# A change to a kernel

A Trainium2 kernel in raw Bass. Each change is traced through the code before it is run; then its result is given, and at the end why.

## The inputs

The reference program's inputs, by name, type and shape:

~~~text
x: float32 [8, 64, 512]
ctx_1024: float32 [8, 1601, 256]
L0_xattn_Wq: float32 [512, 2048]
L0_xattn_Wk: float32 [256, 2048]
L0_xattn_Wv: float32 [256, 2048]
L0_xattn_Wo: float32 [2048, 512]
L0_xattn_gq: float32 [128]
L0_xattn_gk: float32 [128]
L0_attn_w_attn: float32 [512, 1536]
L0_attn_b_attn: float32 [1536]
L0_attn_w_proj: float32 [512, 512]
L0_attn_b_proj: float32 [512]
L0_ffn_w_gate_up: float32 [4096, 512]
L0_ffn_w_proj: float32 [512, 2048]
~~~

## The kernel

This version passes the check below. Parts that the changes do not touch are left out, as marked.

~~~python
import itertools
from contextlib import ExitStack
import concourse.bass as bass
import numpy as np
from concourse import mybir
F32 = mybir.dt.float32
F32R = mybir.dt.float32r
BF16 = mybir.dt.bfloat16
ALU = mybir.AluOpType
ACT = mybir.ActivationFunctionType
AX_X = mybir.AxisListType.X
P = 128
BANK = 512
# ... lines 14 to 24 left out
def products(pe, dst, l_hi, l_lo, r_hi, r_lo, first, last):
    pe.matmul(dst, l_hi, r_hi, start=first, stop=False)
# ... lines 27 to 30 left out
def perceiver_block(nc, x, ctx, ctxT, wq, wk, wkT, wv, wo, gq, gk, w_attn, b_qk, b_v, w_proj, b_proj,
                    wguT, wpT, out):
    B, TQ, DM = x.shape
# ... lines 34 to 39 left out
    KC = CD // P
    HQ = H * TQ
    GH = BANK // HD
    NG = H // GH
# ... lines 44 to 54 left out
    with ExitStack() as whole:
# ... lines 56 to 58 left out
        def bank(i, n=1):
            return ps[:, i * BANK:(i + n) * BANK]
# ... lines 61 to 114 left out
        PART = 8
        LAST = (B - 1) * TT
# ... lines 117 to 149 left out
        run_sum = work.take("run_sum", [P, HQ])
        sum_at = work.at
        col_sum = work.take("col_sum", [P, HQ])
        recip = work.take("recip", [P, HQ])
# ... lines 154 to 288 left out
        summed, sum_spread, sum_guessed, sum_refined = (
            sem("summed"), sem("sum_spread"), sem("sum_guessed"), sem("sum_refined"))
        av_mm, evacuated, pc_stored = sem("av_mm"), sem("evacuated"), sem("pc_stored")
# ... lines 292 to 330 left out
        def evacuations(b, part=None):
            if part is not None:
                return KC * b + part + 1
            return KC * (b + 1) if b < B - 1 else KC * b + NG
# ... lines 335 to 386 left out
        S_BANK, AV_BANK, PART_AV_BANK, PART_SUM_BANK, O_BANK = 2, 4, 0, 6, 4
# ... lines 388 to 396 left out
        width = GH * TQ
        def pe_program(pe):
# ... lines 399 to 412 left out
            def fold(g, c):
# ... lines 414 to 417 left out
                half = slice(c * P, (c + 1) * P)
                for h in range(GH):
                    fold_free(pe, folds)
                    products(pe, bank(F_BANKS[folds % 3]), wkT_hi[:, h, half], wkT_lo[:, h, half],
# ... lines 422 to 424 left out
            def key_bank(s, g):
                kb, cols, i = keys_bank(s, g), slice(g * BANK, (g + 1) * BANK), s % 4
# ... lines 427 to 431 left out
                for k in range(KC):
                    done = products(pe, bank(kb), cT_hi[:, i, k], cT_lo[:, i, k],
                                    wk_hi[:, k, cols], wk_lo[:, k, cols], k == 0, k == KC - 1)
                done.then_inc(keys_mm, 1)
                free[kb] = (k_squared, NG * s + g + 1)
            for n in range(NQT + 3):
                g, m = divmod(n, MT)
                if n < NQT:
                    cols = slice(m * P, (m + 1) * P)
# ... lines 441 to 446 left out
                    for k in range(KD):
# ... lines 448 to 451 left out
                        done = products(pe, bank(Q_BANKS[n % 3]), xT_hi[:, k, cols], xT_lo[:, k, cols],
# ... lines 453 to 477 left out
            def scores(s, half):
                b, t, n = tiles[s]
                i, hh = s % 4, slice(half * BANK, (half + 1) * BANK)
                if half == 0:
# ... lines 482 to 487 left out
                for k in range(KC):
                    done = products(pe, bank(S_BANK + half), cT_hi[:, i, k], cT_lo[:, i, k],
                                    fq_hi[:, b % 2, k, hh], fq_lo[:, b % 2, k, hh], k == 0, k == KC - 1)
                if half == 1:
                    done.then_inc(scores_mm, 1)
            def denominators(v):
# ... lines 494 to 500 left out
                for half in range(2):
                    hh, dst = slice(half * BANK, (half + 1) * BANK), bank(PART_SUM_BANK + half)
                    if v == N - 1:
                        pe.matmul(dst, ones[:], run_sum_hi[:, hh], start=False, stop=False)
                        pe.matmul(dst, ones[:], run_sum_lo[:, hh], start=False, stop=False)
                    pe.matmul(dst, ones[0:n], hi[:, hh], start=v == LAST + PART, stop=False)
                    done = pe.matmul(dst, ones[0:n], lo[:, hh], start=False, stop=v == N - 1)
# ... lines 508 to 510 left out
            def weighted_context(v, c2):
# ... lines 512 to 517 left out
                if t == 0 and b > 0:
                    pe.wait_ge(evacuated, evacuations(b - 1, c2))
# ... lines 520 to 525 left out
                first = AV_BANK if v < LAST + PART else PART_AV_BANK
                cc = slice(c2 * P, (c2 + 1) * P)
                c_hi, c_lo = context_split(v)
                hi, lo = numerators(v)
                for half in range(2):
                    hh = slice(half * BANK, (half + 1) * BANK)
                    done = products(pe, bank(first + c2 * 2 + half), c_hi[:, cc], c_lo[:, cc], hi[:, hh], lo[:, hh], t == 0 or v == LAST + PART,
# ... lines 533 to 536 left out
            def last_context():
# ... lines 538 to 543 left out
                for half in range(2):
                    hh = slice(half * BANK, (half + 1) * BANK)
                    for c2 in range(KC):
                        cc = slice(c2 * P, (c2 + 1) * P)
                        done = products(pe, bank(PART_AV_BANK + c2 * 2 + half), c_hi[:, cc], c_lo[:, cc], hi[:, hh],
                                        lo[:, hh], False, True)
                    done.then_inc(av_mm, 1)
            BEHIND_BANK = {0: ((), (), (), ()), 2: ((), (), (0,), (1,)), 4: ((), (0,), (1, 2), (3,))}
            for s in range(N):
                context = [(u - 1, c2) for u in steps[s] if u > 0 for c2 in range(KC)]
                behind = BEHIND_BANK[len(context)] if s < N - 1 else ((0,), (1,), (), ())
                for g in range(NG):
# ... lines 556 to 559 left out
                            fold(NG - 1, c)
                    if s == 2 and g % 2 == 0:
                        for half in range(2):
                            scores(g // 2, half)
                    if g < 2 and s > 2:
                        scores(s - 1, g)
                    if g == 3 and s in piece_at:
                        ternary_groups(s, piece_at[s])
                    for v, c2 in [context[i] for i in behind[g]]:
                        weighted_context(v, c2)
            for half in range(2):
                scores(N - 1, half)
            for v in range(HELD - 1, N - 1):
                for c2 in range(KC):
                    weighted_context(v, c2)
            last_context()
            def value(head, b0, b1):
                i, bk = head % NH3, value_bank(head)
                pe.wait_ge(wv_lo_done, head + 1)
                pe.wait_ge(pc_lo_done, heads_low(head) - (1 if b1 < B else 0))
                if head == 0:
                    pe.wait_ge(part_steps, KC + 2)
                elif head < 3:
                    pe.wait_ge(part_steps, KC + 2 + 2 * KC * head)
                else:
                    pe.wait_ge(oT_lo_done, head - 1)
                for k in range(KC):
                    sums_hi, sums_lo = (pc[:, b0:b1].rearrange("p b q -> p (b q)") for pc in (pc_hi[i][:, k], pc_lo[:, i, k]))
                    done = products(pe, bank(bk)[:, b0 * TQ:b1 * TQ], wv_hi[:, i, k], wv_lo[:, i, k], sums_hi, sums_lo,
                                    k == 0, k == KC - 1)
                if b1 == B:
                    done.then_inc(value_mm, 1)
            def value_output(m, heads):
# ... lines 593 to 600 stand in the diff
                if heads[-1] == H - 1:
                    done.then_inc(o_done, 1)
                elif len(heads) == 1 and m == MT - 1:
                    done.then_inc(wo_mm, 1)
            value(0, 0, B - 1)
            value(0, B - 1, B)
            value(1, 0, B)
            for head in range(H - NH3):
                for m in range(MT):
                    value_output(m, [head])
                for h in (2,) if head == 0 else (3, 4) if head == 1 else (head + 3,):
                    value(h, 0, B)
            for m in range(2):
                value_output(m, (13, 14))
                value_output(m, (15,))
            value_output(2, (13, 14, 15))
            def y_turn(m):
                pe.wait_ge(ln_norm, MT + m + 1)
                if m >= 2:
                    pe.wait_ge(ln_lo, MT + m - 1)
                for k in range(KD):
                    t = pe.transpose(bank(2 + m % 2)[:, k * P:(k + 1) * P], normed[:, m % 2, k * P:(k + 1) * P],
                                     ident[:])
                t.then_inc(ln_turned, 1)
            def qk_chunk(m0, j):
                n, jj, i = j // PW, j % PW, QK_CHUNKS.index((m0, j))
                ws, toks = slice(jj * P, (jj + 1) * P), slice(m0 * P, (m0 + 2) * P)
                if j == 0:
                    pe.wait_ge(ln_lo, MT + m0 + 2)
                    pe.wait_ge(wa_lo_done, 2 * KD)
                if i < 2:
                    pe.wait_ge(oT_lo_done, H - i)
                elif i < 4:
# ... lines 634 to 644 left out
            def values(m, parts):
                bk = 6 + m % 2
                cols = slice(m * P, (m + 1) * P)
# ... lines 648 to 654 left out
                for k in parts:
                    done = products(pe, bank(bk), yT_hi[:, k, cols], yT_lo[:, k, cols], wa2_hi[:, k], wa2_lo[:, k],
# ... lines 657 to 659 left out
            def causal_scores(m):
# ... lines 661 to 665 left out
                for j in range(HPB):
                    for r in range(4):
                        rows = slice(r * SD, (r + 1) * SD)
                        for half in range(2):
                            tk = slice(m * P + half * TQ, m * P + (half + 1) * TQ)
                            dst = ps[half * TQ:(half + 1) * TQ, r * BANK + j * TQ:r * BANK + (j + 1) * TQ]
# ... lines 672 to 699 left out
            def output(m, parts):
                cols = slice(m * P, (m + 1) * P)
# ... lines 702 to 710 left out
                for k in parts:
                    done = products(pe, bank(OUT_BANKS[m % 2]), aT_hi[:, k, cols], aT_lo[:, k, cols],
# ... lines 713 to 777 left out
            def gate_or_up(f, up, m0, m1):
                bk, blk = (UP_BANKS if up else GATE_BANKS)[f % 2], 3 * (f // 4) + up
                ws, toks = slice(f % 4 * P, (f % 4 + 1) * P), slice(m0 * P, m1 * P)
# ... lines 781 to 806 left out
            def down(f):
# ... lines 808 to 810 left out
                for m in range(MT):
                    cols = slice(m * P, (m + 1) * P)
# ... lines 813 to 818 left out
                    pe.matmul(dst, hT_hi[:, f % 2, cols], w, start=f == 0, stop=False)
                    done = pe.matmul(dst, hT_lo[:, f % 2, cols], w, start=False, stop=f == FT - 1)
# ... lines 821 to 836 left out
            for m in range(MT):
                cols = slice(m * P, (m + 1) * P)
                pe.matmul(bank(7)[:, m:m + 1], sq_sum[:, cols], ones_col[:], start=True, stop=False)
                done = pe.matmul(bank(7)[:, m:m + 1], h_sq[:, (FT - 1) % 2, cols], ones_col[:], start=False, stop=True)
            done.then_inc(ssq_mm, 1)
            down(FT - 1)
        def dve_program(dve):
            def stats(m, first, r):
                i = r * MT + m
                dve.wait_ge(*first)
# ... lines 847 to 851 left out
            def norm(m, dst, r):
                dve.wait_ge(ln_rstd, r * MT + m + 1)
                dve.tensor_scalar(dst, resid[:, m, :], stat[:, m, 6:7], stat[:, m, 7:8],
                                  ALU.subtract, ALU.mult).then_inc(ln_norm, 1)
            def low_turned(m, bk, hi, lo, r):
                cols = slice(m * P, (m + 1) * P)
                dve.wait_ge(ln_hi, r * MT + m + 1)
                low_part(dve, lo[:, :, cols], bank(bk).rearrange("p (k t) -> p k t", k=KD),
                         hi[:, :, cols]).then_inc(ln_lo, 1)
# ... lines 861 to 863 left out
            def low_wkT(g, c):
                half = slice(c * P, (c + 1) * P)
                dve.wait_ge(wkT_hi_done, KC * g + c + 1)
                low_part(dve, wkT_lo[:, :, half], wkT_raw[:, g % 2, :, half],
                         wkT_hi[:, :, half]).then_inc(wkT_lo_done, 1)
            def low_wk(i):
                k, cols = i // NG, slice(i % NG * BANK, (i % NG + 1) * BANK)
                dve.wait_ge(wk_hi_done, i + 1)
                low_part(dve, wk_lo[:, k, cols], wk_raw[:, i % 2], wk_hi[:, k, cols]).then_inc(wk_lo_done, 1)
# ... lines 873 to 899 left out
            for n in range(NQT + 3):
                g, m = divmod(n, MT)
                if n >= 3:
# ... lines 903 to 905 left out
                    cols = slice(mi * P, (mi + 1) * P)
                    dve.scalar_tensor_tensor(
                        out=qT_lo[:, gi % 2, :, cols], in0=bank(T_BANKS[i % 2]).rearrange("p (h t) -> p h t", h=GH),
                        scalar=gain[:, 0:1], in1=qT_hi[:, gi % 2, :, cols].bitcast(F32),
                        op0=ALU.mult, op1=ALU.subtract).then_inc(qT_lo_done, 1)
# ... lines 911 to 914 left out
                if 1 <= n < NQT + 1:
# ... lines 916 to 919 left out
                    dve.tensor_tensor(
                        q_n[:, i % 2].rearrange("p (h d) -> p h d", h=GH),
                        bank(Q_BANKS[i % 3]).rearrange("p (h d) -> p h d", h=GH),
                        q_rstd[:, i].unsqueeze(2).broadcast_to([P, GH, HD]), ALU.mult).then_inc(q_normed, 1)
                if n < NQT:
# ... lines 925 to 929 left out
                    dve.tensor_scalar(r, r, 1.0 / HD, LN_EPS, ALU.mult, ALU.add).then_inc(q_var, 1)
                if n == 1:
# ... lines 932 to 936 left out
                    dve.scalar_tensor_tensor(out=gain[:], in0=gain[:], scalar=float(HD) ** -0.5, in1=gk_col[:],
                                             op0=ALU.mult, op1=ALU.mult).then_inc(gain_done, 1)
# ... lines 939 to 961 left out
            def key_mean(s):
# ... lines 963 to 968 left out
                dve.tensor_scalar(k_mean[0:n, i], k_sum[0:n, i], 1.0 / HD, LN_EPS,
                                  ALU.mult, ALU.add).then_inc(k_var, 1)
            def key_refine(s):
# ... lines 972 to 974 left out
                dve.tensor_tensor(w, y, y, ALU.mult).then_inc(k_refined, 1)
                dve.wait_ge(k_refined, 3 * s + 1)
                dve.scalar_tensor_tensor(out=w, in0=w, scalar=-0.5, in1=k_mean[0:n, i],
                                         op0=ALU.mult, op1=ALU.mult).then_inc(k_refined, 1)
                dve.wait_ge(k_refined, 3 * s + 2)
                dve.scalar_tensor_tensor(out=y, in0=w, scalar=1.5, in1=y,
                                         op0=ALU.add, op1=ALU.mult).then_inc(k_refined, 1)
            def scale_scores(s):
# ... lines 983 to 988 left out
                dve.tensor_tensor(
                    ring_slot(s).rearrange("p (h q) -> p h q", h=H),
                    bank(S_BANK, 2)[0:n].rearrange("p (h q) -> p h q", h=H),
                    k_rstd[0:n, s % 2].unsqueeze(2).broadcast_to([n, H, TQ]), ALU.mult).then_inc(scaled, 1)
# ... lines 993 to 1019 left out
            def rescale_sums():
                dve.wait_ge(part_steps, 2)
                dve.wait_ge(summed, sum_count(LAST + PART - 1))
                dve.tensor_tensor(run_sum[:], run_sum[:], col_max[:], ALU.mult).then_inc(sum_split, 1)
            def rescale_context(c2):
                dve.wait_ge(part_steps, 2)
                dve.wait_ge(pc_stored, 16 * (B - 1))
                dve.wait_ge(av_mm, KC * (LAST + PART - 1) + c2 + 1)
                dve.tensor_tensor(pc_out[:, c2], bank(AV_BANK + 2 * c2, 2), col_max[:], ALU.mult).then_inc(part_steps, 1)
            def numerator_lo(u):
                dve.wait_ge(p_hi_done, u + 1)
                hi, lo = numerators(u)
                low_part(dve, lo, ring_slot(u), hi).then_inc(p_lo_done, 1)
            def track_sum(u):
                b, t, n = tiles[u]
                if t == 0:
                    return
                dve.wait_ge(exped, u + 1)
                if t == 1:
                    if b == 0:
                        dve.wait_ge(consts, 9)
                    else:
                        dve.wait_ge(sum_spread, b)
                    dve.tensor_tensor(run_sum[0:n], ring_slot(u - 1), ring_slot(u), ALU.add).then_inc(summed, 1)
                else:
                    dve.wait_ge(summed, sum_count(u - 1))
                    dve.tensor_tensor(run_sum[0:n], run_sum[0:n], ring_slot(u), ALU.add).then_inc(summed, 1)
            def sum_lo():
                dve.wait_ge(sum_split, 2)
                low_part(dve, run_sum_lo[:], run_sum[:], run_sum_hi[:]).then_inc(sum_split, 1)
            def sum_refine(b):
                dve.wait_ge(sum_guessed, 2 * (b + 1))
                dve.wait_ge(pc_stored, 16 * b)
                dve.tensor_tensor(pc_out[:, 0], col_sum[:], recip[:], ALU.mult).then_inc(sum_refined, 1)
                dve.wait_ge(sum_refined, 2 * b + 1)
# ... lines 1055 to 1068 stand in the diff
                for c2 in range(KC):
                    dve.wait_ge(av_mm, KC * b * TT + KC * (TT - 1) + c2 + 1)
                    dve.tensor_tensor(pc_out[:, c2], bank(AV_BANK + 2 * c2, 2), recip[:], ALU.mult).then_inc(evacuated, 1)
            def last_heads(g):
                cols = slice(g * width, (g + 1) * width)
                return cols, pc_raw[g][:, B - 1] if g < 2 else pc_out[:, :, cols]
            def add_parts(g):
                cols, dst = last_heads(g)
                dve.wait_ge(av_mm, KC * (N - 1) + g // 2 + 1)
                for c2 in range(KC):
                    part = bank(PART_AV_BANK + 2 * c2 + g // 2)[:, g % 2 * width:(g % 2 + 1) * width]
                    dve.tensor_tensor(dst[:, c2], part, pc_out[:, c2, cols], ALU.add).then_inc(part_steps, 1)
            def divide_parts(g):
                cols, dst = last_heads(g)
                dve.wait_ge(part_steps, KC + 2 + KC * (g + 1))
                dve.tensor_tensor(dst, dst, recip[:, cols].unsqueeze(1).broadcast_to([P, KC, width]),
                                  ALU.mult).then_inc(evacuated, 1)
            def ternary_scale(i):
                dve.wait_ge(w_groups, i + 1)
                dve.tensor_scalar(w_scale[:], bank(S_BANK), 1.0 / GROUP, 1e-8, ALU.mult, ALU.max).then_inc(w_steps, 1)
            def ternary_round(i):
                first = 5 * i
                dve.wait_ge(w_steps, first + 1)
                if i > 0:
                    dve.wait_ge(w_out_done, i)
                dve.scalar_tensor_tensor(out=w_q[:], in0=w_scale[:], scalar=257.0 / 512.0, in1=w_abs[:],
                                         op0=ALU.mult, op1=ALU.is_lt).then_inc(w_steps, 1)
                dve.wait_ge(w_steps, first + 2)
                dve.tensor_tensor(w_q[:], w_q[:], w_scale[:], ALU.mult).then_inc(w_steps, 1)
                dve.wait_ge(w_steps, first + 3)
                dve.tensor_tensor(w_q[:], w_q[:], w_abs[:], ALU.subtract).then_inc(w_steps, 1)
                dve.wait_ge(w_steps, first + 4)
                dve.tensor_tensor(w_q[:], w_q[:], w_abs[:], ALU.add).then_inc(w_steps, 1)
                dve.wait_ge(w_steps, first + 5)
# ... lines 1103 to 1105 left out
                dve.tensor_tensor(w_out[:], w_q[:], w_sgn[:], ALU.mult).then_inc(w_out_done, 1)
# ... lines 1107 to 1112 left out
            for s in range(N):
                slots = steps[s]
                first, last = slots[:1], slots[-1:]
# ... lines 1116 to 1118 left out
                if s == 1:
# ... lines 1120 to 1124 left out
                    dve.tensor_scalar(ones[:], ident[:], 0.0, 1.0, ALU.mult, ALU.add).then_inc(ones_done, 1)
                for u in first:
# ... lines 1127 to 1141 left out
                for u in first:
                    track_sum(u)
                    if u == HELD - 1:
                        track_sum(HELD)
                for u in slots[1:]:
                    low_cn(u - 1)
                    numerator_lo(u - 1)
                if s > 0:
                    scale_scores(s - 1)
                    track_max(s - 1)
                if s + 2 < N and tiles[s][1] > 0:
                    low_cT(s + 2)
                for u in slots[1:]:
                    track_sum(u)
                if s in piece_at:
                    ternary_scale(piece_at[s])
                if tiles[s][0] + 1 < B and tiles[s][1] in FQ_STEPS:
                    low_fq(tiles[s][0] + 1, FQ_STEPS.index(tiles[s][1]))
                if s in piece_at:
                    ternary_round(piece_at[s])
                if s + 2 < N and tiles[s][1] == 0:
                    low_cT(s + 2)
                for u in slots:
                    if u > 0 and tiles[u - 1][1] == TT - 1:
                        sum_refine(tiles[u - 1][0])
                if s == N - 1:
                    numerator_lo(HELD - 1)
                    numerator_lo(HELD)
                key_mean(s)
                for u in last if s < N - 2 else (HELD - 2, HELD - 1) if s == N - 2 else (HELD, HELD + 1):
                    low_cn(u)
                if s in EARLY_CN:
                    low_cn(EARLY_CN[s])
            key_refine(N - 1)
            scale_scores(N - 1)
            track_max(N - 1)
            second = LAST + PART
# ... lines 1179 to 1196 stand in the diff
            subtract_max(second + 4)
            numerator_lo(second + 3)
            low_cn(second + 3)
            low_cn(second + 4)
            sum_lo()
            numerator_lo(second + 4)
            rescale_context(0)
            low_head_weights(0)
            low_head_weights(1)
            def low_pc(head):
                g, h, i = head // GH, head % GH, head % NH3
                qs = slice(h * TQ, (h + 1) * TQ)
                for k in range(KC):
                    dve.wait_ge(pc_hi_done, heads_low(head) - KC + k + 1)
                    low_part(dve, pc_lo[:, i, k], pc_raw[g % 2][:, :, k, qs], pc_hi[i][:, k]).then_inc(pc_lo_done, 1)
            def low_pc_early(head):
                qs = slice(head * TQ, (head + 1) * TQ)
                for k in range(KC):
                    dve.wait_ge(pc_hi_done, KC * head + k + 1)
                    low_part(dve, pc_lo[:, head, k, 0:B - 1], pc_raw[0][:, 0:B - 1, k, qs],
                             pc_hi[head][:, k, 0:B - 1]).then_inc(pc_lo_done, 1)
            def low_pc_last(head):
                qs = slice(head * TQ, (head + 1) * TQ)
                dve.wait_ge(pc_hi_done, 2 * KC + head + 1)
                low_part(dve, pc_lo[:, head, :, B - 1], pc_raw[0][:, B - 1, :, qs],
                         pc_hi[head][:, :, B - 1]).then_inc(pc_lo_done, 1)
            def low_wa(n, k):
                i = [(0, 0), (1, 0), (0, 1), (1, 1), (0, 2), (1, 2), (0, 3), (1, 3)].index((n, k)) \
                    if n < 2 else n * KD + k
                dve.wait_ge(wa_hi_done, i + 1)
                hi, lo = wa_split[n]
                low_part(dve, lo[:, k], wa_raw[n][:, k], hi[:, k]).then_inc(wa_lo_done, 1)
            low_pc_early(0)
            last_refine(0)
            add_parts(0)
            divide_parts(0)
            add_parts(1)
            low_pc_last(0)
            low_pc_early(1)
            low_pc_last(1)
            add_parts(2)
            add_parts(3)
            for head in range(H):
                dve.wait_ge(oT_hi_done, head + 1)
# ... lines 1241 to 1252 stand in the diff
                    for n in range(2 if head < H - 1 else 1):
                        low_wa(n, head - 3 * GH)
            def add_value_output(m):
                dve.wait_ge(o_done, m + 1)
                dve.tensor_tensor(resid[:, m, :], resid[:, m, :], bank(O_BANK + m), ALU.add).then_inc(x1_done, 1)
            def y_stats(m):
                stats(m, (x1_done, m + 1), 1)
            def y_normalise(m):
                if m >= 2:
                    dve.wait_ge(ln_turned, MT + m - 1)
                norm(m, normed[:, m % 2, :], 1)
            def value_bias(m):
                dve.wait_ge(v_mm, m + 1)
                if m == 0:
                    dve.wait_ge(bias_in[1], 16)
                dve.tensor_tensor(v_nat[:, m], bank(6 + m % 2), bias_v[:], ALU.add).then_inc(v_biased, 1)
            def causal_shifted(m):
                i = m % 2
                dve.wait_ge(causal_mm, m + 1)
                if m == 0:
                    dve.wait_ge(mask_done, 1)
                if m >= 2:
                    dve.wait_ge(diag_top, m - 1)
                    dve.wait_ge(diag_low, m - 1)
                for r in range(4):
                    dve.scalar_tensor_tensor(
                        out=sc[:, i].rearrange("p (j r) k -> p r j k", r=4)[:, r],
                        in0=bank(r)[:, 0:HPB * TQ].rearrange("p (j k) -> p j k", j=HPB),
                        scalar=float(SD) ** -0.5,
                        in1=mask[:].unsqueeze(1).broadcast_to([P, HPB, TQ]),
                        op0=ALU.mult, op1=ALU.add).then_inc(causal_scaled, 1)
                dve.wait_ge(causal_scaled, 4 * (m + 1))
                dve.tensor_reduce(row_max[:, i], sc[:, i], AX_X, ALU.max).then_inc(causal_max, 1)
                dve.wait_ge(causal_max, m + 1)
                if m in BY_HEADS:
                    dve.tensor_scalar(row_max[:, i], row_max[:, i], -1.0, None, ALU.mult).then_inc(causal_shift, 1)
# ... lines 1289 to 1291 left out
            def causal_probs(m):
                i, hp = m % 2, slice(0, TQ)
# ... lines 1294 to 1303 left out
                dve.tensor_tensor(p_diag[hp, i, :, hp], sc[hp, i], row_scale[hp, i].unsqueeze(2).broadcast_to(
                    [TQ, SH, TQ]), ALU.mult).then_inc(diag_top, 1)
            def low_aT(m):
                cols = slice(m * P, (m + 1) * P)
                dve.wait_ge(aT_hi_done, m + 1)
                low_part(dve, aT_lo[:, :, cols], bank(A_BANKS[m % 2]).rearrange("p (k t) -> p k t", k=KD),
                         aT_hi[:, :, cols]).then_inc(aT_lo_done, 1)
# ... lines 1311 to 1378 left out
            for f in range(FT):
# ... lines 1380 to 1384 left out
                dve.tensor_tensor(hT[:, i], silu[:, i], bank(UP_BANKS[i]), ALU.mult).then_inc(h_done, 1)
# ... lines 1386 to 1394 left out
            dve.tensor_scalar(h_rstd[:], bank(7)[:, 0:MT], 1.0 / FF, FFN_EPS, ALU.mult, ALU.add).then_inc(h_var, 1)
            dve.wait_ge(h_rstd_done, 1)
            for m in range(MT):
                dve.wait_ge(down_mm, FT - 1 + m + 1)
                dve.scalar_tensor_tensor(out=y_out[:, m], in0=bank(2 + m), scalar=h_rstd[:, m:m + 1],
                                         in1=resid[:, m, :], op0=ALU.mult, op1=ALU.add).then_inc(y_done, 1)
        def act_program(act):
# ... lines 1402 to 1413 left out
            def high_wkT(g, c):
                half = slice(c * P, (c + 1) * P)
# ... lines 1416 to 1419 left out
                act.copy(wkT_hi[:, :, half], wkT_raw[:, g % 2, :, half]).then_inc(wkT_hi_done, 1)
            def high_wk(i):
                k, cols = i // NG, slice(i % NG * BANK, (i % NG + 1) * BANK)
                act.wait_ge(wk_in[i % 2], 16 * (i // 2 + 1))
                act.copy(wk_hi[:, k, cols], wk_raw[:, i % 2]).then_inc(wk_hi_done, 1)
# ... lines 1425 to 1433 left out
            def fold_copies(g, c, n):
# ... lines 1435 to 1448 left out
                first = c * HQ + g * GH * TQ
                act.dma_start(qk_dram[1:B, :, first:first + GH * TQ].rearrange("b p n -> p b n"),
# ... lines 1451 to 1547 left out
            def sum_hi():
                act.wait_ge(sum_split, 1)
                act.wait_ge(sum_refined, 2 * (B - 1))
                act.wait_ge(evacuated, evacuations(B - 2))
                act.copy(run_sum_hi[:], run_sum[:]).then_inc(sum_split, 1)
            def sum_log(b):
                act.wait_ge(sum_spread, b + 1)
                if b > 0:
                    act.wait_ge(evacuated, evacuations(b - 1))
                act.activation(recip[:], col_sum[:], ACT.Ln).then_inc(sum_guessed, 1)
            def sum_guess(b):
                act.wait_ge(sum_guessed, 2 * b + 1)
                act.activation(recip[:], recip[:], ACT.Exp, scale=-1.0).then_inc(sum_guessed, 1)
            def last_guess(half):
                first, hh = 2 * (B - 1) + 2 * half, slice(half * BANK, (half + 1) * BANK)
                act.wait_ge(sum_spread, B + half)
                act.activation(recip[:, hh], bank(PART_SUM_BANK + half), ACT.Ln).then_inc(sum_guessed, 1)
                act.wait_ge(sum_guessed, first + 1)
                act.activation(recip[:, hh], recip[:, hh], ACT.Exp, scale=-1.0).then_inc(sum_guessed, 1)
# ... lines 1567 to 1635 left out
                if s < N - 1:
                    for u in slots[-1:] if s < N - 2 else (HELD - 2, HELD - 1):
                        high_cn(u)
                    if s in EARLY_CN:
                        high_cn(EARLY_CN[s])
                if s >= FILL.stop:
                    key_guess(s)
            second = LAST + PART
            numerator_hi(second - 3)
            numerator_hi(second - 2)
            exponential(second - 1)
            numerator_hi(second - 1)
            exponential(second)
            numerator_hi(second)
            exponential(second + 1)
            part_factor()
            numerator_hi(second + 1)
            exponential(second + 2)
            high_cn(second + 2)
            numerator_hi(second + 2)
            exponential(second + 3)
            high_cn(second + 3)
            numerator_hi(second + 3)
            high_cn(second + 4)
            exponential(second + 4)
            sum_hi()
            numerator_hi(second + 4)
            for head in range(NH3):
                high_head_weights(head)
            def high_pc(head):
                g, h, i = head // GH, head % GH, head % NH3
                qs = slice(h * TQ, (h + 1) * TQ)
                if h == 0:
                    for c2 in range(KC):
                        act.wait_ge(pc_in[2 * (g % 2) + c2], 16 * (g // 2 + 1))
                if head == GH:
                    act.wait_ge(evacuated, evacuations(B - 1))
                if head >= NH3:
                    act.wait_ge(value_mm, head - NH3 + 1)
                for k in range(KC):
                    act.copy(pc_hi[i][:, k], pc_raw[g % 2][:, :, k, qs]).then_inc(pc_hi_done, 1)
            def high_pc_early(head):
                qs = slice(head * TQ, (head + 1) * TQ)
                for k in range(KC):
                    if head == 0:
                        act.wait_ge(pc_in[k], 16)
                    else:
                        act.wait_ge(av_mm, KC * (N - 1))
                    act.copy(pc_hi[head][:, k, 0:B - 1], pc_raw[0][:, 0:B - 1, k, qs]).then_inc(pc_hi_done, 1)
            def high_pc_last(head):
                qs = slice(head * TQ, (head + 1) * TQ)
                act.wait_ge(evacuated, KC * (B - 1) + 1)
                act.copy(pc_hi[head][:, :, B - 1], pc_raw[0][:, B - 1, :, qs]).then_inc(pc_hi_done, 1)
            def high_wa(n, k):
                if k == 0:
                    act.wait_ge(wa_in[n], 16)
                    if n == 2:
                        act.wait_ge(pc_lo_done, heads_low(H - 1))
                    if n == 3:
                        act.wait_ge(qk_mm, 2 * NQK - NQK // 2)
                act.copy(wa_split[n][0][:, k], wa_raw[n][:, k]).then_inc(wa_hi_done, 1)
            high_pc_early(0)
            high_pc_early(1)
            last_guess(0)
            last_guess(1)
            high_pc_last(0)
            high_pc_last(1)
            for head in range(H):
                act.wait_ge(value_mm, head + 1)
                if head >= NH3:
                    act.wait_ge(wo_mm, head - NH3 + 1)
                act.copy(oT_hi[:, head % NH3], bank(value_bank(head))).then_inc(oT_hi_done, 1)
                if head + 2 < H:
# ... lines 1709 to 1717 left out
            def causal_exp_heads(m, heads):
                act.wait_ge(causal_shift, m + 1)
                for h in heads:
# ... lines 1721 to 1723 left out
                if heads[-1] == SH - 1:
# ... lines 1725 to 1818 left out
        def pool_program(pool):
# ... lines 1820 to 1826 left out
            for g in range(P // GROUP):
                gs = slice(g * GROUP, (g + 1) * GROUP)
# ... lines 1829 to 1834 left out
            def keep_first(g, c):
                pool.wait_ge(fold_dve, KC * g + c + 1)
                pool.wait_ge(fold_act, 3 * (KC * g + c + 1))
                first = (fq_raw, run_max)[c]
                pool.tensor_scalar(
                    first[:, g * width:(g + 1) * width], folded[:, c, 0].rearrange("p h q -> p (h q)"), 1.0, 0.0,
                    ALU.mult, ALU.add).then_inc(fold_kept, 1)
# ... lines 1842 to 1858 left out
            pool.memset(run_sum[P // 2:], 0.0).then_inc(consts, 1)
            pool.wait_ge(consts, 9)
            for s in range(N):
# ... lines 1862 to 1868 left out
                for u in steps[s]:
                    if u < LAST and tiles[u][1] == TT - 1:
                        b = tiles[u][0]
                        pool.wait_ge(summed, (TT - 1) * (b + 1))
                        if b > 0:
                            pool.wait_ge(sum_refined, 2 * b)
                        pool.partition_all_reduce(col_sum[:], run_sum[:], P,
# ... lines 1876 to 1881 left out
            pool.wait_ge(evacuated, evacuations(B - 1))
# ... lines 1883 to 1892 left out
            def diagonal_low(m):
                i, hp = m % 2, slice(TQ, P)
# ... lines 1895 to 1900 left out
                pool.tensor_tensor(p_diag[hp, i, :, hp], sc[hp, i], row_scale[hp, i].unsqueeze(2).broadcast_to(
                    [TQ, SH, TQ]), ALU.mult).then_inc(diag_low, 1)
            def widen(blk, slots):
                if blk == LATE_BLOCKS:
                    pool.wait_ge(w_bf_in, 2 * 16)
                for k in slots:
                    pool.tensor_scalar(wt[:, blk, k], w_bf[:, blk, k], 1.0, 0.0, ALU.mult, ALU.add).then_inc(
# ... lines 1908 to 1931 left out
            for f in range(FT):
                if f < FT - 1:
                    pool.wait_ge(h_squared, f + 1)
                if f == 0:
                    pool.tensor_scalar(sq_sum[:], h_sq[:, 0], 1.0, 0.0, ALU.mult, ALU.add).then_inc(h_sq_added, 1)
# ... lines 1937 to 1944 left out
        def sp_program(sp):
# ... lines 1946 to 1979 left out
                load_wk(i)
            load_wkT(3)
            load_wk(6)
            load_wk(7)
            def load_cT(s):
                b, t, n = tiles[s]
                if s >= 3:
                    sp.wait_ge(cT_lo_done, s - 2)
                n = min(P, TK - first_row[t])
                sp.dma_start(cT_raw[:, s % 3, :, 0:n], cT_v[b, :, :, first_row[t]:first_row[t] + n]).then_inc(
                    cT_in[s % 3], 16)
            def load_cn(i):
                b, t, n = tiles[cn_seq[i]]
                if i >= 3:
                    sp.wait_ge(cn_lo_done, i - 2)
                sp.dma_start(cn_raw[0:n, i % 3, :], ctx[b, first_row[t]:first_row[t] + n, :]).then_inc(cn_in[i % 3], 16)
            def load_fq(b, k):
                sp.wait_ge(fq_lo_done, KC * b + k)
                sp.dma_start(fq_raw[:], qk_dram[b][:, k * HQ:(k + 1) * HQ]).then_inc(fq_in, 16)
            def load_piece(i):
                if i > 0:
                    sp.wait_ge(w_abs_sgn, 2 * i)
                sp.dma_start(w_raw[:], pieces[i][0]).then_inc(w_in, 16)
            def load_v_weights(g):
                if g >= 2:
                    sp.wait_ge(wv_lo_done, GH * (g - 1))
                    sp.wait_ge(wo_lo_done, GH * (g - 1))
                sp.dma_start(wv_raw[:, g % 2], wv_v[:, :, g * BANK:(g + 1) * BANK]).then_inc(wv_in[g % 2], 16)
                sp.dma_start(wo_raw[:, g % 2], wo_v[:, g * GH:(g + 1) * GH, :]).then_inc(wo_in[g % 2], 16)
            def load_pc(g, b0, b1):
                for c2 in range(KC):
                    first = c2 * HQ + g * width
                    sp.dma_start(pc_raw[g % 2][:, b0:b1, c2, :],
                                 pc_dram[b0:b1, :, first:first + width].rearrange("b p n -> p b n")).then_inc(
                                     pc_in[2 * (g % 2) + c2], 16)
            def store_context(b):
                sp.wait_ge(evacuated, evacuations(b) if b < B - 1 else KC * b + 3)
                dst = pc_dram[b].rearrange("p (k n) -> p k n", k=KC)
                if b < B - 1:
                    sp.dma_start(dst, pc_out[:]).then_inc(pc_stored, 16)
                else:
                    sp.dma_start(dst[:, :, 2 * width:], pc_out[:, :, 2 * width:]).then_inc(pc_stored, 16)
            load_cT(0)
            load_cT(1)
            load_cT(2)
            for s in range(N):
                if s + 3 < N:
                    load_cT(s + 3)
                if s == FIRST_SLOT - 1:
                    sp.wait_ge(fold_mm, GH * KC * NG)
                    load_cn(0)
                    load_cn(1)
                for u in steps[s] + ([EARLY_CN[s]] if s in EARLY_CN else []):
                    load_cn(cn_at[u] + 2)
                    if 1 < u < HELD and tiles[u - 1][1] == 0:
                        store_context(tiles[u - 1][0] - 1)
                if s == 1:
                    sp.wait_ge(fold_out[0], 16 * NG)
                    sp.wait_ge(fold_out[1], 16 * NG)
                    sp.wait_ge(fold_kept, KC * NG)
                    load_fq(1, 0)
                    load_piece(0)
                if tiles[s][1] == FQ_STEPS[0] and tiles[s][0] + 1 < B:
                    load_fq(tiles[s][0] + 1, 1)
                if tiles[s][1] == FQ_STEPS[1] and tiles[s][0] + 2 < B:
                    load_fq(tiles[s][0] + 2, 0)
                if s in piece_at:
                    i = piece_at[s]
                    if i + 1 < NP:
                        load_piece(i + 1)
                    sp.wait_ge(w_out_done, i + 1)
                    sp.dma_start(pieces[i][1], w_out[:]).then_inc(w_stored, 16)
            for i in range(cn_at[HELD - 1] + 3, N):
                load_cn(i)
            sp.wait_ge(scores_mm, N)
            sp.wait_ge(w_stored, 16 * NP)
            load_v_weights(0)
            sp.wait_ge(scaled, N)
            sp.wait_ge(pc_stored, 16 * (B - 1))
            load_pc(0, 0, B - 1)
            load_v_weights(1)
            sp.wait_ge(shifted, N)
            load_pc(1, 0, B - 1)
            sp.wait_ge(evacuated, KC * (B - 1) + 3)
            sp.dma_start(bias_qk[:], b_qk).then_inc(bias_in[0], 16)
            sp.dma_start(bias_v[:], b_v.partition_broadcast(P)).then_inc(bias_in[1], 16)
            sp.dma_start(bias_o[:], b_proj.partition_broadcast(P)).then_inc(bias_in[2], 16)
            store_context(B - 1)
            for head in range(H):
                if head in (1, GH + 1):
                    g = head // GH
                    load_v_weights(g + 2)
                    sp.wait_ge(pc_lo_done, heads_low(GH * (g + 1) - 1))
                    sp.wait_ge(pc_stored, 16 * B)
                    load_pc(g + 2, 0, B)
                if head == 3 * GH - 2:
                    sp.wait_ge(pc_lo_done, heads_low(3 * GH - 1))
                    sp.dma_start(wa_raw[0], wa_src[0]).then_inc(wa_in[0], 16)
                    sp.dma_start(wa_raw[1], wa_src[1]).then_inc(wa_in[1], 16)
            sp.wait_ge(pc_lo_done, heads_low(H - 1))
            sp.dma_start(wa_raw[2], wa_src[2]).then_inc(wa_in[2], 16)
            sp.wait_ge(wa_lo_done, 2 * KD)
            sp.wait_ge(o_done, MT)
            sp.dma_start(wa_raw[3], wa_src[3]).then_inc(wa_in[3], 16)
            sp.dma_start(w_bf[:, 0:LATE_BLOCKS], tern_dram[:, 0:LATE_BLOCKS]).then_inc(w_bf_in, 16)
            sp.wait_ge(v_mm, MT)
            sp.wait_ge(w_bf_in, 16)
            sp.dma_start(w_bf[:, LATE_BLOCKS:], tern_dram[:, LATE_BLOCKS:]).then_inc(w_bf_in, 16)
            for m in range(MT):
                sp.wait_ge(y_done, m + 1)
                sp.dma_start(out_rows[m * P:(m + 1) * P, :], y_out[:, m]).then_inc(out_stored, 16)
            sp.wait_ge(out_stored, 16 * MT)
        with nc.Block() as block:
            block.tensor(pe_program)
            block.vector(dve_program)
            block.scalar(act_program)
            block.gpsimd(pool_program)
            block.sync(sp_program)
def kernel(**inputs):
    import concourse.bacc as bacc
# ... lines 2100 to 2130 left out
~~~

## The check

Each version is built for the chip and then run in the instruction-level simulator with its race detector on. The run must end, and the outputs must be finite and agree with the reference within bounds. A version can fail by a data race, a semaphore race, a deadlock, NaN or inf, wrong values, a read of memory that it has not written, or a refusal by the build. The simulator fills memory that was never written with NaN and refuses most reads of bytes that still belong to an earlier tile.

## Change 1, to the kernel above

~~~diff
--- before.py
+++ after.py
@@ -593,8 +593,8 @@
                 cols = slice(m * P, (m + 1) * P)
                 pe.wait_ge(oT_lo_done, heads[-1] + 1)
                 pe.wait_ge(wo_lo_done, heads[-1] + 1)
-                if heads[0] == 0 and O_BANK + m == PART_SUM_BANK + 1:
-                    pe.wait_ge(sum_refined, 2 * (B - 1) + 3)
+                if heads[0] == 0 and O_BANK + m >= PART_SUM_BANK:
+                    pe.wait_ge(sum_refined, 2 * (B - 1) + 4 * (O_BANK + m - PART_SUM_BANK) + 3)
                 for hd in heads:
                     done = products(pe, bank(O_BANK + m), oT_hi[:, hd % NH3, cols], oT_lo[:, hd % NH3, cols],
                                     wo_hi[:, hd % NH4], wo_lo[:, hd % NH4], hd == 0, hd == H - 1)
@@ -1055,14 +1055,15 @@
                 dve.scalar_tensor_tensor(out=recip[:], in0=pc_out[:, 0], scalar=2.0, in1=recip[:],
                                          op0=ALU.subtract, op1=ALU.mult, reverse0=True).then_inc(sum_refined, 1)
                 dve.wait_ge(sum_refined, 2 * b + 2)
-            def last_refine(half):
-                first, hh = 2 * (B - 1) + 2 * half, slice(half * BANK, (half + 1) * BANK)
-                dve.wait_ge(sum_guessed, first + 2)
+            def last_refine(g):
+                first, half = 2 * (B - 1) + 2 * g, g // 2
+                cols, in_half = slice(g * width, (g + 1) * width), slice(g % 2 * width, (g % 2 + 1) * width)
+                dve.wait_ge(sum_guessed, 2 * (B - 1) + 2 * half + 2)
                 dve.wait_ge(sum_spread, B + half)
-                dve.tensor_tensor(run_sum[:, hh], bank(PART_SUM_BANK + half), recip[:, hh], ALU.mult).then_inc(
-                    sum_refined, 1)
+                dve.tensor_tensor(run_sum[:, cols], bank(PART_SUM_BANK + half)[:, in_half], recip[:, cols],
+                                  ALU.mult).then_inc(sum_refined, 1)
                 dve.wait_ge(sum_refined, first + 1)
-                dve.scalar_tensor_tensor(out=recip[:, hh], in0=run_sum[:, hh], scalar=2.0, in1=recip[:, hh],
+                dve.scalar_tensor_tensor(out=recip[:, cols], in0=run_sum[:, cols], scalar=2.0, in1=recip[:, cols],
                                          op0=ALU.subtract, op1=ALU.mult, reverse0=True).then_inc(sum_refined, 1)
                 dve.wait_ge(sum_refined, first + 2)
             def evacuate(b):
@@ -1179,18 +1180,18 @@
             numerator_lo(second - 3)
             subtract_max(second - 1)
             numerator_lo(second - 2)
-            track_sum(second - 3)
-            track_sum(second - 2)
             subtract_max(second)
             numerator_lo(second - 1)
             subtract_max(second + 1)
             factor_log()
             numerator_lo(second)
             subtract_max(second + 2)
-            rescale_context(1)
+            track_sum(second - 3)
             numerator_lo(second + 1)
             low_cn(second + 2)
+            rescale_context(1)
             subtract_max(second + 3)
+            track_sum(second - 2)
             track_sum(second - 1)
             numerator_lo(second + 2)
             rescale_sums()
@@ -1241,12 +1242,15 @@
                 low_part(dve, oT_lo[:, head % NH3], bank(value_bank(head)), oT_hi[:, head % NH3]).then_inc(oT_lo_done, 1)
                 if head == 0:
                     last_refine(1)
-                if head == 2:
+                if head == 1:
                     divide_parts(1)
                 if head + 2 < H:
                     low_head_weights(head + 2)
                     low_pc(head + 2)
-                if head == 1:
+                if head == 0:
+                    last_refine(2)
+                    last_refine(3)
+                if head == 2:
                     divide_parts(2)
                     divide_parts(3)
                 if head >= 3 * GH:
~~~

### Trace

1. Diff in order.
 - Hunk 1, PE `value_output`: for head 0, banks 6 and 7 (m = 2, 3) now wait on `sum_refined`. Before, only bank 7 waited.
 - Hunk 2, DVE `last_refine`: split from two halves into four groups of `width` columns. It touches `run_sum`, `recip`, banks 6 and 7, `sum_refined`, `sum_guessed` and `sum_spread`.
 - Hunk 3, DVE tail of the score phase: `track_sum(second - 3)`, `track_sum(second - 2)` and `rescale_context(1)` move later. It touches `summed`, `run_sum`, `pc_out[:, 1]` and `part_steps`.
 - Hunk 4, DVE head loop: `divide_parts(1)` moves from head 2 to head 1. `last_refine(2)` and `last_refine(3)` are added after `low_pc` at head 0. `divide_parts(2)` and `divide_parts(3)` move from head 1 to head 2, and all three late items now sit after `low_pc`, except `divide_parts(1)`. It touches `evacuated`, `recip`, `pc_raw[1]` and `pc_out`.

2. Constants. `value` writes `bank(bk)[:, b0 * TQ:b1 * TQ]`, and the causal code splits P into two TQ halves, so TQ = 64. Heads run to 15, so H = 16 and HQ = 1024, which is two banks. The group indices 0..3 give NG = 4 and GH = 4, so `width` is 256. `rescale_context(0)` and `(1)` with two banks each give KC = 2. `qk_chunk` takes pairs of token tiles and O_BANK + m reaches 7, so MT = 4 and B = 8.

3. Hunks 1 and 2, counts. `sum_refine(b)` for b = 0..6 gives `sum_refined` = 14. Then g = 0 gives 15, 16; g = 1 gives 17, 18; g = 2 gives 19, 20; g = 3 gives 21, 22. Bank 6 is last read by the first instruction of g = 1, count 17. Bank 7 is last read by the first instruction of g = 3, count 21. PE waits 14 + 0 + 3 = 17 for m = 2 and 14 + 4 + 3 = 21 for m = 3. Both agree with the last read of each bank.

4. Are the operands right? `in_half` is 0:256 for even g and 256:512 for odd g, and `cols` is g*256 onward, so bank half and `recip` columns match. The guess wait is 14 + 2*half + 2, that is 16 or 18, which is what `last_guess(0)` and `last_guess(1)` produce. Each instruction has one PSUM input and one SBUF input. The read-after-write on `run_sum` is held by `dve.wait_ge(sum_refined, first + 1)`, as the Trainium skill's VectorE page requires, since its DRAIN does not make a same-engine read safe.

5. Could PE's new wait for 21 lock at head 0? PE has issued `value(0)` and `value(1)` before `value_output(m, [0])`, so `value_mm` = 2. DVE at head 0 runs `last_refine(1)`, then `low_head_weights(2)` and `low_pc(2)`, then groups 2 and 3. `low_pc(2)` needs ACT's `high_pc(2)`, where `head >= NH3` is false and `head == GH` is false, so it asks nothing of PE. The head-2 weights were raised by `for head in range(NH3): high_head_weights(head)`. No cycle is seen; the ACT lines 1709 on are left out.

6. Hunk 3. `rescale_sums` waits `summed` for `sum_count(LAST + PART - 1)`, and the three `track_sum` calls still precede it in the order -3, -2, -1, each waiting on its predecessor's count. `rescale_context(1)` still waits `part_steps` 2, `pc_stored` and `av_mm` for its own bank pair, and needs `numerator_lo(second - 1)`, which is issued earlier. `rescale_context(0)` follows. The `part_steps` total before `add_parts` is 4 as before. Whether any ACT item between them waits on `summed` is in lines left out.

7. Hunk 4, refinement before division. `divide_parts(1)` at head 1 follows `last_refine(1)` at head 0, which ends on a wait for 18. `divide_parts(2)` and `(3)` at head 2 follow `last_refine(2)` and `(3)`. Their `part_steps` waits are 4 + 2*(g + 1) = 8, 10, 12, and all four `add_parts` run before the loop. These values are present.

8. Hunk 4, the `evacuated` counts. For b = 0..6, `evacuate` gives 14. Old order: g0 makes 15, then at head 1 g2 makes 16 and g3 makes 17, then at head 2 g1 makes 18, before `low_pc(4)`. New order: g0 15, g1 16 (head 1), g2 17, g3 18 (head 2, after `low_pc(4)`). Who waits? `high_pc_last` needs 15: met by g0. `store_context(B - 1)` needs KC*7 + 3 = 17. `high_pc` has `if head == GH: act.wait_ge(evacuated, evacuations(B - 1))`, that is 14 + 4 = 18.

9. Question: can the 18 be reached when ACT asks for it? ACT at loop head 2 waits `value_mm` 3, copies `oT_hi`, and the preparation for head 4 follows under `if head + 2 < H`. `high_pc(4)` has head == GH, so it stands at `evacuated >= 18`. Before that it makes no `pc_hi_done` increment.

10. DVE at head 2: it waits `oT_hi_done` 3 (met), writes `oT_lo`, then, with `head + 2 < H` true, runs `low_head_weights(4)` and `low_pc(4)`. `low_pc(4)` waits `pc_hi_done` for `heads_low(4) - KC + k + 1`. Increments so far: early 0 and 1 give 4, last 0 and 1 give 6, heads 2 and 3 give 8 and 10. By the same count `heads_low(4)` is 12, so k = 0 waits for 11. Only `high_pc(4)` can supply the eleventh. `divide_parts(2)` and `divide_parts(3)` stand after it in the program, under `if head == 2:`.

11. So ACT waits for 18 with `evacuated` at 16, and DVE waits for 11 with `pc_hi_done` at 10. Can another engine raise either? `evacuated` is incremented only in the evacuation loop and `divide_parts`, both DVE; `pc_hi_done` only in the ACT functions. The Trainium skill's PSUM page calls the VectorE and ScalarE queues strict FIFO, and neither program can pass its own wait. In the old code `divide_parts(1)` at head 2 stood before `low_pc(4)`, which is what completed the 18.

12. The store. With the new order 17 means g0, g1, g2. `sp.dma_start(dst[:, :, 2 * width:], pc_out[:, :, 2 * width:])` would then read columns 768:1024 while `divide_parts(3)` writes them. That race would be real, but count 17 needs `divide_parts(2)`, which stands behind the blocked `low_pc(4)`, so SP stays at its wait for 17.

13. Weighing. The cycle ACT `high_pc(4)` → `evacuated` 18 → DVE `divide_parts(3)` → behind `low_pc(4)` → `pc_hi_done` from `high_pc(4)` holds on every schedule. The store race lies beyond it and is not reached. Hunks 1 and 2 balance; the unseen ACT lines could only matter to hunk 3 marginally. The forecast is a deadlock at head 2.

Verdict before the run: it deadlocks (chance of passing: 2 in 100).

### Result

The version deadlocked.

~~~text
DeadlockException: Deadlock detected!
simulate(): machine quiescent with 20 timeline(s) still parked — deadlock:
  core 0 I-12591: parked on SemWait { wait: SyncWait { sync_type: semaphore, id: 195, ant_name: Some("pc_hi_done"), wait_mode: sem_ge_imm, wait_value: Some(11), wait_reg: None }, receive_overhead_ns: 7 }
  core 0 I-17351: parked on SemWait { wait: SyncWait { sync_type: semaphore, id: 172, ant_name: Some("evacuated"), wait_mode: sem_ge_imm, wait_value: Some(18), wait_reg: None }, receive_overhead_ns: 4 }
  core 0 I-17936: parked on SemWait { wait: SyncWait { sync_type: semaphore, id: 172, ant_name: Some("evacuated"), wait_mode: sem_ge_imm, wait_value: Some(18), wait_reg: None }, receive_overhead_ns: 35 }
[cut]
~~~

## Trying a fix

Steps 9 to 11 found it: `pc_hi_done` 11 is `low_pc(4)` on DVE, and one `evacuated` 18 is ACT's `high_pc(4)`. The message is cut. A repair needs both divisions before `low_pc(4)`, and SP's two waits at 18, since step 12's store race then becomes reachable.

~~~diff
--- before.py
+++ after.py
@@ -1245,4 +1245,7 @@
                 if head == 1:
                     divide_parts(1)
+                if head == 2:
+                    divide_parts(2)
+                    divide_parts(3)
                 if head + 2 < H:
                     low_head_weights(head + 2)
@@ -1251,7 +1254,4 @@
                     last_refine(2)
                     last_refine(3)
-                if head == 2:
-                    divide_parts(2)
-                    divide_parts(3)
                 if head >= 3 * GH:
                     for n in range(2 if head < H - 1 else 1):
@@ -2018,5 +2018,5 @@
                                      pc_in[2 * (g % 2) + c2], 16)
             def store_context(b):
-                sp.wait_ge(evacuated, evacuations(b) if b < B - 1 else KC * b + 3)
+                sp.wait_ge(evacuated, evacuations(b))
                 dst = pc_dram[b].rearrange("p (k n) -> p k n", k=KC)
                 if b < B - 1:
@@ -2065,5 +2065,5 @@
             sp.wait_ge(shifted, N)
             load_pc(1, 0, B - 1)
-            sp.wait_ge(evacuated, KC * (B - 1) + 3)
+            sp.wait_ge(evacuated, KC * (B - 1) + NG)
             sp.dma_start(bias_qk[:], b_qk).then_inc(bias_in[0], 16)
             sp.dma_start(bias_v[:], b_v.partition_broadcast(P)).then_inc(bias_in[1], 16)
~~~

At head 2 DVE now raises `evacuated` to 17 and 18 before it asks for `high_pc(4)`, and nothing it needs for that comes from a wait behind 18. The store waits for all four groups, so `divide_parts(3)` is ordered before it. The bias loads also come after the last read of `recip`. The remaining risk is a left-out wait or a reuse of memory after head 2, which the deadlock hid. Chance of passing: 88 in 100.

The patched version passed the check.

The run confirms that the deadlock is gone and that no second fault shows in the simulator; the patched version was not run on a chip. The patch cures the cycle but gives up dividing after `low_pc(4)`. "A repair needs both divisions before `low_pc(4)`" is false: ACT's wait could fall to 16, since only groups 0 and 1 write `pc_raw`. SP's store wait would still have to rise to 18. That the bias loads need 18 is a guess at left-out buffers; no run tested that hunk alone.

## Why change 1 failed

Each queue meets its waits in order, as the code and the Trainium skill's PSUM page (strict FIFO) give it, so a count must not depend on work behind a wait that the waiting engine can meet only after its own wait. ACT's wait for all four groups stands in the passing kernel too. There `divide_parts(1)` made the last count at head 2, before `low_pc(4)`. A chip would hang too (not run).

The trace in hindsight. The forecast was right. Steps 8 to 11 decided it.

Step 4 is false in "Each instruction has one PSUM input and one SBUF input": the `scalar_tensor_tensor` reads `run_sum` and `recip`, both SBUF.

Step 13 is false in "the unseen ACT lines could only matter to hunk 3 marginally": step 9's placing of `high_pc(4)` rests on them, and the result bears that placing out.

Step 1's "all three late items now sit after `low_pc`, except `divide_parts(1)`" miscounts: four calls sit there, `last_refine(2)`, `last_refine(3)`, `divide_parts(2)` and `divide_parts(3)`.

The store race of step 12 was not reached; the patched version rules it out by waiting for 18. Step 6's doubt is answered by the patched version, which passes with hunk 3 unchanged.

To carry over. When increments of a counting semaphore are reordered, list which producers each waited count now stands for, and check that none of them sits behind a wait that, directly or through another engine, needs work which the waiting engine does only after its own wait. Work that it does before that wait is harmless: `divide_parts(1)` at head 1 stands behind `low_pc(2)`, which `high_pc(2)` feeds.
